# A change to a kernel

A Trainium2 kernel in raw Bass. Each change is traced through the code before it is run; then its result is given, and at the end why.

## The inputs

From the reference program:

~~~python
kernel_name = 'mk_flamingo_gated_d1_seqx_r2_4541a5'
~~~

The reference program's inputs, by name, type and shape:

~~~text
x: float32 [32, 224, 512]
ctx_768: float32 [32, 750, 384]
mask_BxS_bk0: bool [32, 224]
g_xattn: float32 [1]
g_ffn: float32 [1]
L0_xattn_Wq: float32 [512, 512]
L0_xattn_Wkv: float32 [1024, 384]
L0_ffn_w1: float32 [2048, 512]
L0_ffn_b1: float32 [2048]
L0_ffn_w2: float32 [512, 2048]
L0_ffn_b2: float32 [512]
~~~

## The kernel

This version passes the check below. Parts that the changes do not touch are left out, as marked.

~~~python
from contextlib import ExitStack
import concourse.bass as bass
from concourse import mybir
F32, F32R = mybir.dt.float32, mybir.dt.float32r
BF16, F16 = mybir.dt.bfloat16, mybir.dt.float16
I32, U8 = mybir.dt.int32, mybir.dt.uint8
ALU = mybir.AluOpType
ACT = mybir.ActivationFunctionType
AX = mybir.AxisListType
LN_EPS = 1e-5
RMS_EPS = 1e-5
CLIP = 1e-5
LEVELS = 127.0
ROUND = 12582912.0
HALF_BIAS = 1536.0
ROUND_HALF = ROUND + 0x6600
def gated_cross_attention_bit_ffn(nc, x, ctx_t, mask_row, mask_col, g_xattn, g_ffn,
                                  wq_t, wkv_t, w1_t, b1, w2_t, b2, out):
    B, S, D = x.shape
    C, M = ctx_t.shape[1], ctx_t.shape[2]
    F = w1_t.shape[1]
    H = 16
    HD = D // H
    SCALE = HD ** -0.5
    DC, CC, FC = D // 128, C // 128, F // 128
    NBLK = 4
    R = S // NBLK
    HPG = 128 // HD
    NG = H // HPG
    NP = H // 2
    PW = 2 * HD
    RM = R + 1
    RP = 2 * RM
    MJ = 6
    MC = M // MJ
    MH = MJ // 2
    BANK = 512
    SEGS = ((0, BANK), (BANK, M))
    QTR = 8
    NQ = B // QTR
    ROWS = B * S
    NT = ROWS // 128
    NX = 4
    FS = F // BANK
    WP = F // 2
    KH = ((0, M // 2 + 1), (M // 2 + 1, M))
    assert 2 * DC == QTR and DC * F == FC * D and QTR % 2 == 0 and HPG == 4 and NG == 4 and CC == 3
    assert RP <= 128 and MC * MJ == M and NT * 128 == ROWS and NT % NX == 0
    assert (F * D) & (F * D - 1) == 0
    outer = ExitStack()
    with outer:
        def sem(name):
            return outer.enter_context(nc.semaphore(name))
        def allocator(stack):
            return lambda name, shape, dt=F32: stack.enter_context(nc.sbuf_tensor(name, shape, dt))
        attn_d = nc.dram_tensor("attn_rows", [ROWS, D], F32, kind="Internal").ap()
        vmean_d = nc.dram_tensor("vmean_rows", [B, D], F32, kind="Internal").ap()
        x_flat = x.rearrange("b s d -> (b s) d")
        out_flat = out.rearrange("b s d -> (b s) d")
        psum = outer.enter_context(nc.psum_tensor("psum", [128, 8, BANK], F32))
        banks = psum[:].rearrange("p a b -> p (a b)")
        sb = allocator(outer)
        gates = sb("gates", [128, 2])
        ident = sb("ident", [128, 128])
        ident_h = sb("ident_h", [128, 128], F16)
        half = sb("half", [128, 1])
        w_mean = sb("w_mean", [128, 2])
        w_q = sb("w_q", [128, DC * F + FC * D], BF16)
        w1_q = w_q[:, 0:DC * F].rearrange("p (c n) -> p c n", c=DC)
        w2_q = w_q[:, DC * F:].rearrange("p (c n) -> p c n", c=FC)
        phase_a = ExitStack()
        sb = allocator(phase_a)
# ... lines 73 to 102 left out
        rden = sb("rden", [RM, 2 * NP])
# ... lines 104 to 129 left out
        a_gate, a_flag, a_mcol = sem("a_gate"), sem("a_flag"), sem("a_mcol")
# ... lines 131 to 136 left out
        own_ident, own_var, own_dve, own_w, own_o = sem("own_ident"), sem("own_var"), sem("own_dve"), sem("own_w"), sem("own_o")
        met_pe, met_pool, met_sp, met_slow = sem("met_pe"), sem("met_pool"), sem("met_sp"), sem("met_slow")
# ... lines 139 to 153 left out
        ONE = 1
        primed = (a_k, a_kh, a_kl, a_v, a_va, a_vd, a_yh, a_yl, a_y, a_yfree, a_w, a_wuse,
                  a_wsum, a_wmm, a_wmean, a_fill, *last.primed(), *rest.primed())
        RB = NBLK - 1
# ... lines 158 to 186 left out
        def loads_ahead(b):
            return not isinstance(b, int) or b + 2 < B
        def projects_ahead(b):
            return not isinstance(b, int) or b + 1 < B
        def has_part(b):
            return not isinstance(b, int) or b >= 0
        def more_pairs(t, n):
            return not isinstance(t, int) or 2 * (t + n) < B
        def rows(t, b, k, n=1):
            return t[bass.ds(b * S + k * R, n * R), :]
        def one_row(t):
            return t.rearrange("(a n) -> a n", a=1)
        with nc.Block() as block:
# ... lines 200 to 477 left out
            def _(dve):
# ... lines 479 to 503 left out
                def moments(p, n, arrived):
                    dve.wait_ge(p.x, arrived)
                    dve.bn_stats(x_stats[:], xa[:]).then_inc(own_dve, 1)
                    dve.wait_ge(own_dve, 1)
                    dve.bn_aggr(x_mv[:], x_stats[:]).then_inc(p.mv, 1)
                    dve.sem_clear(own_dve)
                def normalise(p, n, col):
                    at_ = slice(col, col + 1) if isinstance(col, int) else bass.ds(col, 1)
                    dve.wait_ge(p.rstd, n + 1 + ONE)
                    dve.tensor_tensor(x_keep[:], x_rstd[:], mcol[:, at_], ALU.mult).then_inc(own_dve, 1)
                    dve.wait_ge(own_dve, 1)
                    dve.tensor_scalar(xa[:], xa[:], x_mv[:, 0:1], x_keep[:], ALU.subtract, ALU.mult).then_inc(p.xn, 1)
                    dve.sem_clear(own_dve)
# ... lines 517 to 523 left out
                def negated_max(p, n0, g, e):
                    i = 2 * g + e
                    dve.wait_ge(p.s, n0 + (i + 1))
                    dve.tensor_reduce(nmax[:, i:i + 1], ps_score[e][0:RP], AX.X, ALU.max, negate=True).then_inc(p.max, 1)
# ... lines 528 to 545 left out
                def divided(p, n, stored):
                    dve.wait_ge(p.rows, n + 1 + ONE)
                    dve.reciprocal(rden[:], ps_den).then_inc(own_dve, 1)
                    dve.wait_ge(own_dve, 1)
                    dve.wait_ge(p.st, stored)
                    dve.tensor_tensor(attn[:].rearrange("p (m e d) -> p m e d", m=NP, e=2),
                                      ps_rows.rearrange("p (m e d) -> p m e d", m=NP, e=2),
                                      rden[:].rearrange("p (e m a) -> p m e a", e=2, a=1).to_broadcast([RM, NP, 2, HD]),
                                      ALU.mult).then_inc(p.on, 1)
                    dve.sem_clear(own_dve)
                def weights(b, late):
# ... lines 557 to 567 left out
                    dve.wait_ge(own_w, 2)
                    dve.tensor_scalar(out_, w_part[:], ROUND, 1.0, ALU.subtract, ALU.mult).then_inc(a_wuse, 1)
                    dve.sem_clear(own_w)
                moments(last, 0, 32 + ONE)
                normalise(last, 0, RB)
                def even(b, t, late):
# ... lines 574 to 776 left out
                def sums(p):
                    for e in range(2):
                        mm = pe.matmul(ps_den[:, NP * e:NP * e + NP], ident[0:RP, RM * e:RM * e + RM], den[:],
                                       start=True, stop=True)
                    mm.then_inc(p.rows, 1)
# ... lines 782 to 1010 left out
        sb = allocator(phase_b)
        round_col = sb("round_col", [128, 2])
        w_gated = sb("w_gated", [128, 1])
        b1_row = sb("b1_row", [128, F])
        b2_row = sb("b2_row", [128, D])
        b2_gated = sb("b2_gated", [128, D])
        xb, ab = sb("xb", [128, NX, D]), sb("ab", [128, NX, D])
        x1 = sb("x1", [128, NX, D])
        x1b = sb("x1b", [128, 2, D])
        xc = sb("xc", [128, 2, D])
        x_st, x_mv2 = sb("x_st", [128, 6]), sb("x_mv2", [128, 2, 2])
        cols = sb("cols", [128, 2, 16])
        xq = sb("xq", [128, 2, D])
        xq_t = sb("xq_t", [128, 2, DC * 128], BF16)
        hid = sb("hid", [128, 2, F])
        junk = sb("junk", [128, F], BF16)
        hq = sb("hq", [128, 2, F])
        hq_t = sb("hq_t", [128, 2, FC * 128], BF16)
        yo = sb("yo", [128, 2, D])
        (NEGM, FVAR, FAC, XMAX, XCLIP, XINV, XS, XDEQ, HSS, HMS, HR, HMAX, HCLIP, HINV, HS, HDEQ) = range(16)
        halves = psum[:].bitcast(F16)
        ps_ht = [halves[:, 4 + g, :] for g in range(2)]
        ps_y = psum[:, 6, :]
        ps_x = halves[:, 7, 0:DC * 128]
        b_bias = sem("b_bias")
        b_ld = [sem(f"b_ld{i}") for i in range(NX)]
        b_st = [sem(f"b_st{i}") for i in range(2)]
        b_const, b_wg, b_b2 = sem("b_const"), sem("b_wg"), sem("b_b2")
        t_x1, t_x1b = sem("t_x1"), sem("t_x1b")
        t_mv, t_fac, t_xc, t_xq = sem("t_mv"), sem("t_fac"), sem("t_xc"), sem("t_xq")
        t_xt, t_xe, t_h, t_he = sem("t_xt"), sem("t_xe"), sem("t_h"), sem("t_he")
        t_g, t_ss, t_ms, t_hr, t_hs = sem("t_g"), sem("t_ss"), sem("t_ms"), sem("t_hr"), sem("t_hs")
        t_hq, t_ht, t_ha, t_hd = sem("t_hq"), sem("t_ht"), sem("t_ha"), sem("t_hd")
        t_y, t_ye, t_yo = sem("t_y"), sem("t_ye"), sem("t_yo")
        own_ab, own_fac, own_st, own_cols = sem("own_ab"), sem("own_fac"), sem("own_st"), sem("own_cols")
        def exists(k):
            return not isinstance(k, int) or 0 <= k < NT
        def is_step(s, n):
            return isinstance(s, int) and s == n
        def run_steps(eng, step):
            full = (NT - 2) // NX
            for s in range(-2, NX):
                step(s, s, 0)
            with eng.Fori(1, full) as u:
                for j in range(NX):
                    step(eng.snap(u * NX + j), j, u)
            for s in range(full * NX, NT + 2):
                step(s, s - full * NX, full)
        with nc.Block() as block:
            @block.sync
            def _(sp):
                def load(k, slot):
                    sp.dma_start(xb[:, slot, :], x_flat[bass.ds(k * 128, 128), :]).then_inc(b_ld[slot], 16)
                    sp.dma_start(ab[:, slot, :], attn_d[bass.ds(k * 128, 128), :]).then_inc(b_ld[slot], 16)
                def store(k, half_):
                    sp.wait_ge(t_yo, k + 1)
                    sp.dma_start(out_flat[bass.ds(k * 128, 128), :], yo[:, half_, :]).then_inc(b_st[half_], 16)
                load(0, 0)
                load(1, 1)
                sp.dma_start(b1_row[:], one_row(b1).to_broadcast([128, F])).then_inc(b_bias, 16)
                sp.dma_start(b2_row[:], one_row(b2).to_broadcast([128, D])).then_inc(b_bias, 16)
                for k in range(2, NX):
                    load(k, k)
                with sp.Fori(1, NT // NX) as u:
                    for j in range(NX):
                        sp.wait_ge(t_x1, u * NX + j - NX + 1)
                        load(u * NX + j, j)
                        store(u * NX + j - NX, j % 2)
                for k in range(NT - NX, NT):
                    store(k, k % 2)
                sp.wait_ge(b_st[0], 16 * (NT // 2))
                sp.wait_ge(b_st[1], 16 * (NT // 2))
            @block.gpsimd
            def _(pool):
                pool.memset(round_col[:, 0:1], ROUND).then_inc(b_const, 1)
                pool.memset(round_col[:, 1:2], ROUND_HALF).then_inc(b_const, 1)
                def step(s, j, u):
                    if is_step(s, 0):
                        pool.wait_ge(b_bias, 32)
                        pool.tensor_scalar(b2_gated[:], b2_row[:], gates[:, 1:2], 1.0, ALU.mult, ALU.mult).then_inc(b_b2, 1)
                        pool.wait_ge(b_b2, 1)
                    def result():
                        if exists(s - 2):
                            pool.wait_ge(t_ye, s - 1)
                            pool.wait_ge(t_x1b, s - 1)
                            pool.tensor_tensor(yo[:, j % 2, :], yo[:, j % 2, :], x1b[:, j % 2, :], ALU.add).then_inc(t_yo, 1)
                    k = s + 2
                    if not exists(k):
                        result()
                    if exists(k):
                        slot, c = (j + 2) % NX, cols[:, j % 2, :]
                        pool.wait_ge(b_ld[slot], 32 * (u + (j + 2) // NX + 1))
                        pool.sem_inc(met_pool, 1)
                        if exists(k - NX):
                            pool.wait_ge(t_x1b, k - NX + 1)
                            pool.sem_inc(met_pool, 1)
                        pool.tensor_scalar(ab[:, slot, :], ab[:, slot, :], gates[:, 0:1], 1.0, ALU.mult, ALU.mult).then_inc(own_ab, 1)
                        pool.wait_ge(own_ab, 1)
                        pool.tensor_tensor(x1[:, slot, :], xb[:, slot, :], ab[:, slot, :], ALU.add).then_inc(t_x1, 1)
                        pool.sem_clear(own_ab)
                        result()
                        pool.wait_ge(t_mv, k + 1)
                        pool.sem_inc(met_pool, 1)
                        pool.tensor_scalar(c[:, FVAR:FVAR + 1], x_mv2[:, j % 2, 1:2], 1.0 + RMS_EPS, LN_EPS * RMS_EPS,
                                           ALU.mult, ALU.add).then_inc(own_fac, 1)
                        pool.wait_ge(own_fac, 1)
                        pool.tensor_tensor(c[:, FAC:FAC + 1], c[:, FVAR:FVAR + 1], half[:], ALU.pow).then_inc(t_fac, 1)
                        pool.sem_clear(own_fac)
                        if exists(s):
                            pool.wait_ge(t_xq, s + 1)
                            pool.sem_inc(met_pool, 1)
                        pool.tensor_scalar(xc[:, j % 2, :], x1[:, slot, :], c[:, NEGM:NEGM + 1], 1.0, ALU.add, ALU.mult).then_inc(t_xc, 1)
                    if exists(s):
                        c = cols[:, j % 2, :]
                        pool.wait_ge(t_ms, s + 1)
                        pool.tensor_tensor(c[:, HR:HR + 1], c[:, HMS:HMS + 1], half[:], ALU.pow).then_inc(t_hr, 1)
                        pool.wait_ge(t_xq, s + 1)
                        if exists(s - 2):
                            pool.wait_ge(t_yo, s - 1)
                        pool.tensor_tensor(x1b[:, j % 2, :], x1[:, j % NX, :], b2_gated[:], ALU.add).then_inc(t_x1b, 1)
                run_steps(pool, step)
            @block.scalar
            def _(act):
                act.wait_ge(b_const, 2)
                def step(s, j, u):
                    c = cols[:, j % 2, :]
                    if exists(s):
                        for i in range(FS):
                            seg = hid[:, j % 2, BANK * i:BANK * i + BANK]
                            act.wait_ge(t_he, FS * s + (i + 1))
                            act.activation(seg, seg, ACT.Gelu).then_inc(t_g, 1)
                    if exists(s - 1):
                        act.wait_ge(t_ht, 2 * s)
                        act.activation(hq_t[:, (j - 1) % 2, F // 2:], ps_ht[1], ACT.Copy, bias=-HALF_BIAS).then_inc(t_ha, 1)
                    if exists(s):
                        act.wait_ge(t_g, FS * s + FS)
                        if exists(s - 1):
                            act.wait_ge(t_ss, s)
                        act.activation(junk[:], hid[:, j % 2, :], ACT.Square, accum_out=c[:, HSS:HSS + 1]).then_inc(t_ss, 1)
                    if exists(s - 1):
                        p = (j - 1) % 2
                        act.wait_ge(t_y, s)
                        if exists(s - 3):
                            act.wait_ge(b_st[p], 16 * (2 * u + (j - 3) // 2 + 1))
                        act.activation(yo[:, p, :], ps_y, ACT.Copy, scale=cols[:, p, HDEQ:HDEQ + 1]).then_inc(t_ye, 1)
                    if exists(s):
                        act.wait_ge(t_hs, s + 1)
                        act.activation(hq[:, j % 2, :], hid[:, j % 2, :], ACT.Identity, scale=c[:, HS:HS + 1],
                                       bias=round_col[:, 1:2]).then_inc(t_hq, 1)
                run_steps(act, step)
            @block.vector
            def _(dve):
                dve.tensor_tensor(w_gated[:], w_mean[:, 1:2], gates[:, 1:2], ALU.mult).then_inc(b_wg, 1)
                dve.wait_ge(b_wg, 1)
                def step(s, j, u):
                    c, slot = cols[:, j % 2, :], (j + 2) % NX
                    hidden, ahead = exists(s), exists(s + 2)
                    if is_step(s, 0):
                        dve.wait_ge(b_bias, 32)
                    if hidden:
                        if exists(s - 2):
                            dve.wait_ge(t_hq, s - 1)
                        for i in range(FS):
                            dve.wait_ge(t_h, FS * s + (i + 1))
                            n = slice(BANK * i, BANK * i + BANK)
                            dve.scalar_tensor_tensor(out=hid[:, j % 2, n], in0=psum[:, i, :], scalar=c[:, XDEQ:XDEQ + 1],
                                                     in1=b1_row[:, n], op0=ALU.mult, op1=ALU.add).then_inc(t_he, 1)
                    if exists(s + 1):
                        dve.wait_ge(t_xt, s + 2)
                        dve.tensor_scalar(xq_t[:, (j + 1) % 2, :], ps_x, HALF_BIAS, 1.0, ALU.subtract, ALU.mult).then_inc(t_xe, 1)
                    if exists(s - 1):
                        dve.wait_ge(t_ht, 2 * s - 1)
                        dve.tensor_scalar(hq_t[:, (j - 1) % 2, 0:F // 2], ps_ht[0], HALF_BIAS, 1.0,
                                          ALU.subtract, ALU.mult).then_inc(t_hd, 1)
                    if ahead:
                        dve.wait_ge(t_x1, s + 3)
                        dve.bn_stats(x_st[:], x1[:, slot, :]).then_inc(own_st, 1)
                        dve.wait_ge(own_st, 1)
                        dve.bn_aggr(x_mv2[:, j % 2, :], x_st[:]).then_inc(own_st, 1)
                        dve.wait_ge(own_st, 2)
                        dve.tensor_scalar(c[:, NEGM:NEGM + 1], x_mv2[:, j % 2, 0:1], -1.0, None, ALU.mult).then_inc(t_mv, 1)
                        dve.sem_clear(own_st)
                    if hidden:
                        dve.wait_ge(t_g, FS * s + FS)
                        dve.tensor_reduce(c[:, HMAX:HMAX + 1], hid[:, j % 2, :], AX.X, ALU.max,
                                          apply_absolute_value=True).then_inc(own_cols, 1)
                        dve.wait_ge(t_ss, s + 1)
                        dve.tensor_scalar(c[:, HMS:HMS + 1], c[:, HSS:HSS + 1], 1.0 / F, RMS_EPS, ALU.mult, ALU.add).then_inc(t_ms, 1)
                    h = 1 if hidden else 0
                    x = 1 if ahead else 0
                    if ahead:
                        dve.wait_ge(t_xc, s + 3)
                        dve.tensor_reduce(c[:, XMAX:XMAX + 1], xc[:, j % 2, :], AX.X, ALU.max,
                                          apply_absolute_value=True).then_inc(own_cols, 1)
                    if hidden:
                        dve.wait_ge(t_hr, s + 1)
                        dve.wait_ge(own_cols, h)
                        dve.tensor_scalar(c[:, HCLIP:HCLIP + 1], c[:, HMAX:HMAX + 1], c[:, HR:HR + 1], CLIP,
                                          ALU.mult, ALU.max).then_inc(own_cols, 1)
                    if ahead:
                        dve.wait_ge(t_fac, s + 3)
                        dve.wait_ge(own_cols, h + x)
                        dve.tensor_scalar(c[:, XCLIP:XCLIP + 1], c[:, XMAX:XMAX + 1], c[:, FAC:FAC + 1], CLIP,
                                          ALU.mult, ALU.max).then_inc(own_cols, 1)
                    if hidden:
                        dve.wait_ge(own_cols, h + x + h)
                        dve.reciprocal(c[:, HINV:HINV + 1], c[:, HCLIP:HCLIP + 1]).then_inc(own_cols, 1)
                    if ahead:
                        dve.wait_ge(own_cols, 2 * (h + x))
                        dve.reciprocal(c[:, XINV:XINV + 1], c[:, XCLIP:XCLIP + 1]).then_inc(own_cols, 1)
                    if hidden:
                        dve.tensor_scalar(c[:, HDEQ:HDEQ + 1], c[:, HCLIP:HCLIP + 1], 1.0 / LEVELS, w_gated[:], ALU.mult, ALU.mult)
                        dve.wait_ge(own_cols, 2 * (h + x) + h)
                        dve.tensor_scalar(c[:, HS:HS + 1], c[:, HINV:HINV + 1], LEVELS, c[:, HR:HR + 1], ALU.mult, ALU.mult).then_inc(t_hs, 1)
                    if ahead:
                        dve.wait_ge(own_cols, 3 * (h + x))
                        dve.tensor_scalar(c[:, XS:XS + 1], c[:, XINV:XINV + 1], LEVELS, c[:, FAC:FAC + 1],
                                          ALU.mult, ALU.mult).then_inc(own_cols, 1)
                        dve.tensor_scalar(c[:, XDEQ:XDEQ + 1], c[:, XCLIP:XCLIP + 1], 1.0 / LEVELS, w_mean[:, 0:1],
                                          ALU.mult, ALU.mult).then_inc(own_cols, 1)
                        if exists(s):
                            dve.wait_ge(t_xt, s + 1)
                        dve.wait_ge(own_cols, 3 * (h + x) + 1)
                        dve.tensor_scalar(xq[:, j % 2, :], xc[:, j % 2, :], c[:, XS:XS + 1], ROUND_HALF, ALU.mult, ALU.add).then_inc(t_xq, 1)
                        dve.wait_ge(own_cols, 3 * (h + x) + 2)
                    if hidden or ahead:
                        dve.sem_clear(own_cols)
                run_steps(dve, step)
            @block.tensor
            def _(pe):
                def low_halves(t, n):
                    return t.bitcast(F16).rearrange("p (n e) -> p n e", e=2)[:, 128 * n:128 * n + 128, 0]
                def step(s, j, u):
                    if exists(s):
                        pe.wait_ge(t_xe, s + 1)
                        for i in range(FS):
                            if exists(s - 1):
                                pe.wait_ge(t_he, FS * s + (i + 1 - FS))
                            for c in range(DC):
                                mm = pe.matmul(psum[:, i, :], xq_t[:, j % 2, 128 * c:128 * c + 128],
                                               w1_q[:, c, BANK * i:BANK * i + BANK], start=(c == 0), stop=(c == DC - 1))
                            mm.then_inc(t_h, 1)
                    if exists(s + 1):
                        pe.wait_ge(t_xq, s + 2)
                        if exists(s):
                            pe.wait_ge(t_xe, s + 1)
                        for c in range(DC):
                            mm = pe.transpose(ps_x[:, 128 * c:128 * c + 128], low_halves(xq[:, (j + 1) % 2, :], c), ident_h[:])
                        mm.then_inc(t_xt, 1)
                    if exists(s - 1):
                        p = (j - 1) % 2
                        pe.wait_ge(t_hq, s)
                        for g in range(2):
                            if exists(s - 2):
                                pe.wait_ge((t_hd, t_ha)[g], s - 1)
                            for c in range(FC // 2):
                                mm = pe.transpose(ps_ht[g][:, 128 * c:128 * c + 128],
                                                  low_halves(hq[:, p, :], FC // 2 * g + c), ident_h[:])
                            mm.then_inc(t_ht, 1)
                        if exists(s - 2):
                            pe.wait_ge(t_ye, s - 1)
                        for c in range(FC):
                            if c == 0:
                                pe.wait_ge(t_hd, s)
                            if c == FC // 2:
                                pe.wait_ge(t_ha, s)
                            mm = pe.matmul(ps_y, hq_t[:, p, 128 * c:128 * c + 128], w2_q[:, c, :],
                                           start=(c == 0), stop=(c == FC - 1))
                        mm.then_inc(t_y, 1)
                run_steps(pe, step)
_LAUNCH = ("x", "ctx_t", "mask_row", "mask_col", "g_xattn", "g_ffn", "wq_t", "wkv_t", "w1_t", "b1", "w2_t", "b2")
def kernel(x, ctx_768, mask_BxS_bk0, g_xattn, g_ffn, L0_xattn_Wq, L0_xattn_Wkv,
# ... lines 1283 to 1295 left out
    for name in _LAUNCH:
        a = np.ascontiguousarray(laid_out[name])
        arrays["in_" + name] = a
        args.append(nc.dram_tensor("in_" + name, a.shape, mybir.dt.from_np(a.dtype), kind="ExternalInput").ap())
    out = nc.dram_tensor("out_rows", x.shape, F32, kind="ExternalOutput").ap()
# ... lines 1301 to 1304 left out
~~~

## The check

Each version is built for the chip and then run in the instruction-level simulator with its race detector on. The run must end, and the outputs must be finite and agree with the reference within bounds. A version can fail by a data race, a semaphore race, a deadlock, NaN or inf, wrong values, a read of memory that it has not written, or a refusal by the build. The simulator fills memory that was never written with NaN and refuses most reads of bytes that still belong to an earlier tile.

## Change 1, to the kernel above

~~~diff
--- before.py
+++ after.py
@@ -41,11 +41,11 @@
     ROWS = B * S
     NT = ROWS // 128
     NX = 4
-    FS = F // BANK
+    FU = F // 2
     WP = F // 2
     KH = ((0, M // 2 + 1), (M // 2 + 1, M))
     assert 2 * DC == QTR and DC * F == FC * D and QTR % 2 == 0 and HPG == 4 and NG == 4 and CC == 3
-    assert RP <= 128 and MC * MJ == M and NT * 128 == ROWS and NT % NX == 0
+    assert RP <= 128 and MC * MJ == M and NT * 128 == ROWS and NT % NX == 0 and FU == 2 * BANK
     assert (F * D) & (F * D - 1) == 0
     outer = ExitStack()
     with outer:
@@ -547,6 +547,8 @@
                     dve.wait_ge(p.rows, n + 1 + ONE)
                     dve.reciprocal(rden[:], ps_den).then_inc(own_dve, 1)
                     dve.wait_ge(own_dve, 1)
+                    dve.tensor_scalar(rden[:], rden[:], gates[0:RM, 0:1], 1.0, ALU.mult, ALU.mult).then_inc(own_dve, 1)
+                    dve.wait_ge(own_dve, 2)
                     dve.wait_ge(p.st, stored)
                     dve.tensor_tensor(attn[:].rearrange("p (m e d) -> p m e d", m=NP, e=2),
                                       ps_rows.rearrange("p (m e d) -> p m e d", m=NP, e=2),
@@ -570,6 +572,7 @@
                     dve.sem_clear(own_w)
                 moments(last, 0, 32 + ONE)
                 normalise(last, 0, RB)
+                dve.wait_ge(a_gate, 1)
                 def even(b, t, late):
                     n0, n1, m = b * NP + ONE, b * (2 * NP) + ONE, b + 1
                     negated_max(last, n0, 0, 0)
@@ -1009,17 +1012,18 @@
         phase_b = ExitStack()
         outer.enter_context(phase_b)
         sb = allocator(phase_b)
-        round_col = sb("round_col", [128, 2])
+        round_col = sb("round_col", [128, 1])
         w_gated = sb("w_gated", [128, 1])
+        gelu_in, bias_out = sb("gelu_in", [128, 1]), sb("bias_out", [128, 1])
         b1_row = sb("b1_row", [128, F])
         b2_row = sb("b2_row", [128, D])
         b2_gated = sb("b2_gated", [128, D])
         xb, ab = sb("xb", [128, NX, D]), sb("ab", [128, NX, D])
         x1 = sb("x1", [128, NX, D])
-        x1b = sb("x1b", [128, 2, D])
+        x1b = sb("x1b", [128, NX, D])
         xc = sb("xc", [128, 2, D])
-        x_st, x_mv2 = sb("x_st", [128, 6]), sb("x_mv2", [128, 2, 2])
-        cols = sb("cols", [128, 2, 16])
+        x_st, x_mv2 = sb("x_st", [128, 2, 6]), sb("x_mv2", [128, 2, 2])
+        cols = sb("cols", [128, NX, 16])
         xq = sb("xq", [128, 2, D])
         xq_t = sb("xq_t", [128, 2, DC * 128], BF16)
         hid = sb("hid", [128, 2, F])
@@ -1027,35 +1031,33 @@
         hq = sb("hq", [128, 2, F])
         hq_t = sb("hq_t", [128, 2, FC * 128], BF16)
         yo = sb("yo", [128, 2, D])
-        (NEGM, FVAR, FAC, XMAX, XCLIP, XINV, XS, XDEQ, HSS, HMS, HR, HMAX, HCLIP, HINV, HS, HDEQ) = range(16)
+        (FVAR, FAC, XMAX, XCLIP, XINV, XS, HSS, HMS, HR, HMAX, HCLIP, HINV, HS, HDEQ) = range(14)
         halves = psum[:].bitcast(F16)
+        ps_h = [banks[:, FU * i:FU * i + FU] for i in range(2)]
         ps_ht = [halves[:, 4 + g, :] for g in range(2)]
         ps_y = psum[:, 6, :]
         ps_x = halves[:, 7, 0:DC * 128]
         b_bias = sem("b_bias")
         b_ld = [sem(f"b_ld{i}") for i in range(NX)]
         b_st = [sem(f"b_st{i}") for i in range(2)]
-        b_const, b_wg, b_b2 = sem("b_const"), sem("b_wg"), sem("b_b2")
+        b_const, b_wg, b_b1, b_b2 = sem("b_const"), sem("b_wg"), sem("b_b1"), sem("b_b2")
         t_x1, t_x1b = sem("t_x1"), sem("t_x1b")
-        t_mv, t_fac, t_xc, t_xq = sem("t_mv"), sem("t_fac"), sem("t_xc"), sem("t_xq")
+        t_mv, t_fac, t_xc, t_xs, t_xq = sem("t_mv"), sem("t_fac"), sem("t_xc"), sem("t_xs"), sem("t_xq")
         t_xt, t_xe, t_h, t_he = sem("t_xt"), sem("t_xe"), sem("t_h"), sem("t_he")
-        t_g, t_ss, t_ms, t_hr, t_hs = sem("t_g"), sem("t_ss"), sem("t_ms"), sem("t_hr"), sem("t_hs")
+        t_g, t_ss, t_hr, t_max, t_hs = sem("t_g"), sem("t_ss"), sem("t_hr"), sem("t_max"), sem("t_hs")
         t_hq, t_ht, t_ha, t_hd = sem("t_hq"), sem("t_ht"), sem("t_ha"), sem("t_hd")
         t_y, t_ye, t_yo = sem("t_y"), sem("t_ye"), sem("t_yo")
-        own_ab, own_fac, own_st, own_cols = sem("own_ab"), sem("own_fac"), sem("own_st"), sem("own_cols")
+        own_fac, own_ms, own_st, own_h, own_x = sem("own_fac"), sem("own_ms"), sem("own_st"), sem("own_h"), sem("own_x")
         def exists(k):
             return not isinstance(k, int) or 0 <= k < NT
-        def is_step(s, n):
-            return isinstance(s, int) and s == n
         def run_steps(eng, step):
-            full = (NT - 2) // NX
-            for s in range(-2, NX):
-                step(s, s, 0)
-            with eng.Fori(1, full) as u:
+            for s in range(-3, NX):
+                step(s, s % NX, 0)
+            with eng.Fori(1, NT // NX - 1) as u:
                 for j in range(NX):
                     step(eng.snap(u * NX + j), j, u)
-            for s in range(full * NX, NT + 2):
-                step(s, s - full * NX, full)
+            for s in range(NT - NX, NT + 4):
+                step(s, s % NX, s // NX)
         with nc.Block() as block:
             @block.sync
             def _(sp):
@@ -1082,173 +1084,204 @@
                 sp.wait_ge(b_st[1], 16 * (NT // 2))
             @block.gpsimd
             def _(pool):
-                pool.memset(round_col[:, 0:1], ROUND).then_inc(b_const, 1)
-                pool.memset(round_col[:, 1:2], ROUND_HALF).then_inc(b_const, 1)
+                pool.memset(round_col[:], ROUND_HALF).then_inc(b_const, 1)
+                def sums(s, j, u):
+                    k = s + 3
+                    slot = (j + 3) % NX
+                    pool.wait_ge(b_ld[slot], 32 * (u + (j + 3) // NX + 1) if not isinstance(s, int) else 32 * (k // NX + 1))
+                    pool.sem_inc(met_pool, 1)
+                    if exists(k - NX):
+                        pool.wait_ge(t_x1b, k - NX + 1)
+                        pool.wait_ge(t_xc, k - NX + 1)
+                        pool.sem_inc(met_pool, 1)
+                    pool.tensor_tensor(x1[:, slot, :], xb[:, slot, :], ab[:, slot, :], ALU.add).then_inc(t_x1, 1)
                 def step(s, j, u):
-                    if is_step(s, 0):
+                    if isinstance(s, int) and s == 0:
                         pool.wait_ge(b_bias, 32)
                         pool.tensor_scalar(b2_gated[:], b2_row[:], gates[:, 1:2], 1.0, ALU.mult, ALU.mult).then_inc(b_b2, 1)
                         pool.wait_ge(b_b2, 1)
-                    def result():
-                        if exists(s - 2):
-                            pool.wait_ge(t_ye, s - 1)
-                            pool.wait_ge(t_x1b, s - 1)
-                            pool.tensor_tensor(yo[:, j % 2, :], yo[:, j % 2, :], x1b[:, j % 2, :], ALU.add).then_inc(t_yo, 1)
+                    k = s - 1
+                    if exists(k):
+                        c = cols[:, (j - 1) % NX, :]
+                        pool.wait_ge(t_ss, k + 1)
+                        pool.sem_inc(met_pool, 1)
+                        pool.tensor_scalar(c[:, HMS:HMS + 1], c[:, HSS:HSS + 1], 1.0 / F, RMS_EPS, ALU.mult, ALU.add).then_inc(own_ms, 1)
+                        pool.wait_ge(own_ms, 1)
+                        pool.tensor_tensor(c[:, HR:HR + 1], c[:, HMS:HMS + 1], half[:], ALU.pow).then_inc(t_hr, 1)
+                        pool.sem_clear(own_ms)
+                    if exists(s):
+                        if exists(s - NX):
+                            pool.wait_ge(t_yo, s - NX + 1)
+                            pool.sem_inc(met_pool, 1)
+                        pool.wait_ge(t_x1, s + 1)
+                        pool.sem_inc(met_pool, 1)
+                        pool.tensor_tensor(x1b[:, j % NX, :], x1[:, j % NX, :], b2_gated[:], ALU.add).then_inc(t_x1b, 1)
+                    k = s - 3
+                    if exists(k):
+                        half_, slot = (j - 3) % 2, (j - 3) % NX
+                        pool.wait_ge(t_ye, k + 1)
+                        pool.wait_ge(t_x1b, k + 1)
+                        pool.sem_inc(met_pool, 1)
+                        pool.tensor_tensor(yo[:, half_, :], yo[:, half_, :], x1b[:, slot, :], ALU.add).then_inc(t_yo, 1)
                     k = s + 2
-                    if not exists(k):
-                        result()
                     if exists(k):
-                        slot, c = (j + 2) % NX, cols[:, j % 2, :]
-                        pool.wait_ge(b_ld[slot], 32 * (u + (j + 2) // NX + 1))
+                        slot, c, h = (j + 2) % NX, cols[:, (j + 2) % NX, :], j % 2
+                        pool.wait_ge(t_mv, k + 1)
+                        if exists(k - 2):
+                            pool.wait_ge(t_xq, k - 1)
                         pool.sem_inc(met_pool, 1)
-                        if exists(k - NX):
-                            pool.wait_ge(t_x1b, k - NX + 1)
-                            pool.sem_inc(met_pool, 1)
-                        pool.tensor_scalar(ab[:, slot, :], ab[:, slot, :], gates[:, 0:1], 1.0, ALU.mult, ALU.mult).then_inc(own_ab, 1)
-                        pool.wait_ge(own_ab, 1)
-                        pool.tensor_tensor(x1[:, slot, :], xb[:, slot, :], ab[:, slot, :], ALU.add).then_inc(t_x1, 1)
-                        pool.sem_clear(own_ab)
-                        result()
-                        pool.wait_ge(t_mv, k + 1)
-                        pool.sem_inc(met_pool, 1)
-                        pool.tensor_scalar(c[:, FVAR:FVAR + 1], x_mv2[:, j % 2, 1:2], 1.0 + RMS_EPS, LN_EPS * RMS_EPS,
+                        pool.tensor_scalar(xc[:, h, :], x1[:, slot, :], x_mv2[:, h, 0:1], 1.0, ALU.subtract, ALU.mult).then_inc(t_xc, 1)
+                        pool.tensor_scalar(c[:, FVAR:FVAR + 1], x_mv2[:, h, 1:2], 1.0 + RMS_EPS, LN_EPS * RMS_EPS,
                                            ALU.mult, ALU.add).then_inc(own_fac, 1)
                         pool.wait_ge(own_fac, 1)
                         pool.tensor_tensor(c[:, FAC:FAC + 1], c[:, FVAR:FVAR + 1], half[:], ALU.pow).then_inc(t_fac, 1)
                         pool.sem_clear(own_fac)
-                        if exists(s):
-                            pool.wait_ge(t_xq, s + 1)
-                            pool.sem_inc(met_pool, 1)
-                        pool.tensor_scalar(xc[:, j % 2, :], x1[:, slot, :], c[:, NEGM:NEGM + 1], 1.0, ALU.add, ALU.mult).then_inc(t_xc, 1)
-                    if exists(s):
-                        c = cols[:, j % 2, :]
-                        pool.wait_ge(t_ms, s + 1)
-                        pool.tensor_tensor(c[:, HR:HR + 1], c[:, HMS:HMS + 1], half[:], ALU.pow).then_inc(t_hr, 1)
-                        pool.wait_ge(t_xq, s + 1)
-                        if exists(s - 2):
-                            pool.wait_ge(t_yo, s - 1)
-                        pool.tensor_tensor(x1b[:, j % 2, :], x1[:, j % NX, :], b2_gated[:], ALU.add).then_inc(t_x1b, 1)
+                    if exists(s + 3):
+                        sums(s, j, u)
+                    if exists(k):
+                        pool.wait_ge(t_xs, k + 1)
+                        if exists(k - 2):
+                            pool.wait_ge(t_xt, k - 1)
+                        pool.sem_inc(met_pool, 1)
+                        pool.tensor_scalar(xq[:, h, :], xc[:, h, :], c[:, XS:XS + 1], ROUND_HALF, ALU.mult, ALU.add).then_inc(t_xq, 1)
                 run_steps(pool, step)
             @block.scalar
             def _(act):
-                act.wait_ge(b_const, 2)
+                act.wait_ge(b_const, 1)
+                act.wait_ge(b_wg, 3)
                 def step(s, j, u):
-                    c = cols[:, j % 2, :]
+                    k = s - 2
+                    if exists(k):
+                        act.wait_ge(t_ht, 2 * k + 2)
+                        if exists(k - 2):
+                            act.wait_ge(t_y, k - 1)
+                        act.activation(hq_t[:, j % 2, F // 2:], ps_ht[1], ACT.Copy, bias=-HALF_BIAS).then_inc(t_ha, 1)
+                    k = s - 3
+                    if exists(k):
+                        half_, c = (j - 3) % 2, cols[:, (j - 3) % NX, :]
+                        act.wait_ge(t_y, k + 1)
+                        if exists(k - 2):
+                            act.wait_ge(b_st[half_], 16 * (k // 2) if isinstance(s, int) else 16 * (2 * u + (j - 3) // 2))
+                        act.activation(yo[:, half_, :], ps_y, ACT.Copy, scale=c[:, HDEQ:HDEQ + 1]).then_inc(t_ye, 1)
+                    k = s - 1
+                    if exists(k):
+                        h, c = (j - 1) % 2, cols[:, (j - 1) % NX, :]
+                        act.wait_ge(t_hs, k + 1)
+                        if exists(k - 2):
+                            act.wait_ge(t_ht, 2 * (k - 2) + 2)
+                        act.activation(hq[:, h, :], hid[:, h, :], ACT.Identity, scale=c[:, HS:HS + 1],
+                                       bias=round_col[:]).then_inc(t_hq, 1)
                     if exists(s):
-                        for i in range(FS):
-                            seg = hid[:, j % 2, BANK * i:BANK * i + BANK]
-                            act.wait_ge(t_he, FS * s + (i + 1))
-                            act.activation(seg, seg, ACT.Gelu).then_inc(t_g, 1)
-                    if exists(s - 1):
-                        act.wait_ge(t_ht, 2 * s)
-                        act.activation(hq_t[:, (j - 1) % 2, F // 2:], ps_ht[1], ACT.Copy, bias=-HALF_BIAS).then_inc(t_ha, 1)
-                    if exists(s):
-                        act.wait_ge(t_g, FS * s + FS)
+                        for i in range(2):
+                            seg = hid[:, j % 2, FU * i:FU * i + FU]
+                            act.wait_ge(t_he, 2 * s + i + 1)
+                            act.activation(seg, seg, ACT.Gelu, scale=gelu_in[:, 0:1]).then_inc(t_g, 1)
+                        act.wait_ge(t_g, 2 * s + 2)
                         if exists(s - 1):
                             act.wait_ge(t_ss, s)
-                        act.activation(junk[:], hid[:, j % 2, :], ACT.Square, accum_out=c[:, HSS:HSS + 1]).then_inc(t_ss, 1)
-                    if exists(s - 1):
-                        p = (j - 1) % 2
-                        act.wait_ge(t_y, s)
-                        if exists(s - 3):
-                            act.wait_ge(b_st[p], 16 * (2 * u + (j - 3) // 2 + 1))
-                        act.activation(yo[:, p, :], ps_y, ACT.Copy, scale=cols[:, p, HDEQ:HDEQ + 1]).then_inc(t_ye, 1)
-                    if exists(s):
-                        act.wait_ge(t_hs, s + 1)
-                        act.activation(hq[:, j % 2, :], hid[:, j % 2, :], ACT.Identity, scale=c[:, HS:HS + 1],
-                                       bias=round_col[:, 1:2]).then_inc(t_hq, 1)
+                        act.activation(junk[:], hid[:, j % 2, :], ACT.Square,
+                                       accum_out=cols[:, j % NX, HSS:HSS + 1]).then_inc(t_ss, 1)
                 run_steps(act, step)
             @block.vector
             def _(dve):
+                dve.reciprocal(bias_out[:], w_mean[:, 0:1]).then_inc(b_wg, 1)
                 dve.tensor_tensor(w_gated[:], w_mean[:, 1:2], gates[:, 1:2], ALU.mult).then_inc(b_wg, 1)
-                dve.wait_ge(b_wg, 1)
+                dve.tensor_scalar(gelu_in[:], w_mean[:, 0:1], 1.0 / LEVELS, 1.0, ALU.mult, ALU.mult).then_inc(b_wg, 1)
+                dve.wait_ge(b_wg, 3)
+                def moments(s, j):
+                    k, slot, h = s + 2, (j + 2) % NX, j % 2
+                    dve.wait_ge(t_x1, k + 1)
+                    dve.bn_stats(x_st[:, h, :], x1[:, slot, :]).then_inc(own_st, 1)
+                    dve.wait_ge(own_st, 1)
+                    dve.bn_aggr(x_mv2[:, h, :], x_st[:, h, :]).then_inc(t_mv, 1)
+                    dve.sem_clear(own_st)
                 def step(s, j, u):
-                    c, slot = cols[:, j % 2, :], (j + 2) % NX
-                    hidden, ahead = exists(s), exists(s + 2)
-                    if is_step(s, 0):
+                    if isinstance(s, int) and s == 0:
                         dve.wait_ge(b_bias, 32)
-                    if hidden:
+                        dve.tensor_scalar(b1_row[:], b1_row[:], bias_out[:], LEVELS, ALU.mult, ALU.mult).then_inc(b_b1, 1)
+                        dve.wait_ge(b_b1, 1)
+                    k = s - 2
+                    if exists(k):
+                        dve.wait_ge(t_ht, 2 * k + 1)
+                        if exists(k - 2):
+                            dve.wait_ge(t_y, k - 1)
+                        dve.tensor_scalar(hq_t[:, j % 2, 0:F // 2], ps_ht[0], HALF_BIAS, 1.0,
+                                          ALU.subtract, ALU.mult).then_inc(t_hd, 1)
+                    k = s - 1
+                    if exists(k):
+                        c = cols[:, (j - 1) % NX, :]
+                        dve.wait_ge(t_hr, k + 1)
+                        dve.wait_ge(t_max, k + 1)
+                        dve.tensor_scalar(c[:, HCLIP:HCLIP + 1], c[:, HMAX:HMAX + 1], c[:, HR:HR + 1], CLIP,
+                                          ALU.mult, ALU.max).then_inc(own_h, 1)
+                        dve.wait_ge(own_h, 1)
+                        dve.reciprocal(c[:, HINV:HINV + 1], c[:, HCLIP:HCLIP + 1]).then_inc(own_h, 1)
+                        dve.tensor_scalar(c[:, HDEQ:HDEQ + 1], c[:, HCLIP:HCLIP + 1], 1.0 / LEVELS, w_gated[:],
+                                          ALU.mult, ALU.mult).then_inc(own_h, 1)
+                        dve.wait_ge(own_h, 3)
+                        dve.tensor_scalar(c[:, HS:HS + 1], c[:, HINV:HINV + 1], LEVELS, c[:, HR:HR + 1],
+                                          ALU.mult, ALU.mult).then_inc(t_hs, 1)
+                        dve.sem_clear(own_h)
+                    if exists(s + 2):
+                        moments(s, j)
+                    if exists(s):
+                        c = cols[:, j % NX, :]
                         if exists(s - 2):
                             dve.wait_ge(t_hq, s - 1)
-                        for i in range(FS):
-                            dve.wait_ge(t_h, FS * s + (i + 1))
-                            n = slice(BANK * i, BANK * i + BANK)
-                            dve.scalar_tensor_tensor(out=hid[:, j % 2, n], in0=psum[:, i, :], scalar=c[:, XDEQ:XDEQ + 1],
+                        for i in range(2):
+                            n = slice(FU * i, FU * i + FU)
+                            dve.wait_ge(t_h, 2 * s + i + 1)
+                            dve.scalar_tensor_tensor(out=hid[:, j % 2, n], in0=ps_h[i], scalar=c[:, XCLIP:XCLIP + 1],
                                                      in1=b1_row[:, n], op0=ALU.mult, op1=ALU.add).then_inc(t_he, 1)
                     if exists(s + 1):
                         dve.wait_ge(t_xt, s + 2)
                         dve.tensor_scalar(xq_t[:, (j + 1) % 2, :], ps_x, HALF_BIAS, 1.0, ALU.subtract, ALU.mult).then_inc(t_xe, 1)
-                    if exists(s - 1):
-                        dve.wait_ge(t_ht, 2 * s - 1)
-                        dve.tensor_scalar(hq_t[:, (j - 1) % 2, 0:F // 2], ps_ht[0], HALF_BIAS, 1.0,
-                                          ALU.subtract, ALU.mult).then_inc(t_hd, 1)
-                    if ahead:
-                        dve.wait_ge(t_x1, s + 3)
-                        dve.bn_stats(x_st[:], x1[:, slot, :]).then_inc(own_st, 1)
-                        dve.wait_ge(own_st, 1)
-                        dve.bn_aggr(x_mv2[:, j % 2, :], x_st[:]).then_inc(own_st, 1)
-                        dve.wait_ge(own_st, 2)
-                        dve.tensor_scalar(c[:, NEGM:NEGM + 1], x_mv2[:, j % 2, 0:1], -1.0, None, ALU.mult).then_inc(t_mv, 1)
-                        dve.sem_clear(own_st)
-                    if hidden:
-                        dve.wait_ge(t_g, FS * s + FS)
-                        dve.tensor_reduce(c[:, HMAX:HMAX + 1], hid[:, j % 2, :], AX.X, ALU.max,
-                                          apply_absolute_value=True).then_inc(own_cols, 1)
-                        dve.wait_ge(t_ss, s + 1)
-                        dve.tensor_scalar(c[:, HMS:HMS + 1], c[:, HSS:HSS + 1], 1.0 / F, RMS_EPS, ALU.mult, ALU.add).then_inc(t_ms, 1)
-                    h = 1 if hidden else 0
-                    x = 1 if ahead else 0
-                    if ahead:
-                        dve.wait_ge(t_xc, s + 3)
+                    k = s + 2
+                    if exists(k):
+                        c = cols[:, (j + 2) % NX, :]
+                        dve.wait_ge(t_xc, k + 1)
                         dve.tensor_reduce(c[:, XMAX:XMAX + 1], xc[:, j % 2, :], AX.X, ALU.max,
-                                          apply_absolute_value=True).then_inc(own_cols, 1)
-                    if hidden:
-                        dve.wait_ge(t_hr, s + 1)
-                        dve.wait_ge(own_cols, h)
-                        dve.tensor_scalar(c[:, HCLIP:HCLIP + 1], c[:, HMAX:HMAX + 1], c[:, HR:HR + 1], CLIP,
-                                          ALU.mult, ALU.max).then_inc(own_cols, 1)
-                    if ahead:
-                        dve.wait_ge(t_fac, s + 3)
-                        dve.wait_ge(own_cols, h + x)
+                                          apply_absolute_value=True).then_inc(own_x, 1)
+                        dve.wait_ge(t_fac, k + 1)
+                        dve.wait_ge(own_x, 1)
                         dve.tensor_scalar(c[:, XCLIP:XCLIP + 1], c[:, XMAX:XMAX + 1], c[:, FAC:FAC + 1], CLIP,
-                                          ALU.mult, ALU.max).then_inc(own_cols, 1)
-                    if hidden:
-                        dve.wait_ge(own_cols, h + x + h)
-                        dve.reciprocal(c[:, HINV:HINV + 1], c[:, HCLIP:HCLIP + 1]).then_inc(own_cols, 1)
-                    if ahead:
-                        dve.wait_ge(own_cols, 2 * (h + x))
-                        dve.reciprocal(c[:, XINV:XINV + 1], c[:, XCLIP:XCLIP + 1]).then_inc(own_cols, 1)
-                    if hidden:
-                        dve.tensor_scalar(c[:, HDEQ:HDEQ + 1], c[:, HCLIP:HCLIP + 1], 1.0 / LEVELS, w_gated[:], ALU.mult, ALU.mult)
-                        dve.wait_ge(own_cols, 2 * (h + x) + h)
-                        dve.tensor_scalar(c[:, HS:HS + 1], c[:, HINV:HINV + 1], LEVELS, c[:, HR:HR + 1], ALU.mult, ALU.mult).then_inc(t_hs, 1)
-                    if ahead:
-                        dve.wait_ge(own_cols, 3 * (h + x))
+                                          ALU.mult, ALU.max).then_inc(own_x, 1)
+                        dve.wait_ge(own_x, 2)
+                        dve.reciprocal(c[:, XINV:XINV + 1], c[:, XCLIP:XCLIP + 1]).then_inc(own_x, 1)
+                        dve.wait_ge(own_x, 3)
                         dve.tensor_scalar(c[:, XS:XS + 1], c[:, XINV:XINV + 1], LEVELS, c[:, FAC:FAC + 1],
-                                          ALU.mult, ALU.mult).then_inc(own_cols, 1)
-                        dve.tensor_scalar(c[:, XDEQ:XDEQ + 1], c[:, XCLIP:XCLIP + 1], 1.0 / LEVELS, w_mean[:, 0:1],
-                                          ALU.mult, ALU.mult).then_inc(own_cols, 1)
-                        if exists(s):
-                            dve.wait_ge(t_xt, s + 1)
-                        dve.wait_ge(own_cols, 3 * (h + x) + 1)
-                        dve.tensor_scalar(xq[:, j % 2, :], xc[:, j % 2, :], c[:, XS:XS + 1], ROUND_HALF, ALU.mult, ALU.add).then_inc(t_xq, 1)
-                        dve.wait_ge(own_cols, 3 * (h + x) + 2)
-                    if hidden or ahead:
-                        dve.sem_clear(own_cols)
+                                          ALU.mult, ALU.mult).then_inc(t_xs, 1)
+                        dve.sem_clear(own_x)
+                    if exists(s):
+                        dve.wait_ge(t_g, 2 * s + 2)
+                        dve.tensor_reduce(cols[:, j % NX, HMAX:HMAX + 1], hid[:, j % 2, :], AX.X, ALU.max,
+                                          apply_absolute_value=True).then_inc(t_max, 1)
                 run_steps(dve, step)
             @block.tensor
             def _(pe):
                 def low_halves(t, n):
                     return t.bitcast(F16).rearrange("p (n e) -> p n e", e=2)[:, 128 * n:128 * n + 128, 0]
                 def step(s, j, u):
+                    k = s - 2
+                    if exists(k):
+                        pe.wait_ge(t_hq, k + 1)
+                        for g in range(2):
+                            if exists(k - 1):
+                                pe.wait_ge((t_hd, t_ha)[g], k)
+                            for c in range(FC // 2):
+                                mm = pe.transpose(ps_ht[g][:, 128 * c:128 * c + 128],
+                                                  low_halves(hq[:, j % 2, :], FC // 2 * g + c), ident_h[:])
+                            mm.then_inc(t_ht, 1)
                     if exists(s):
                         pe.wait_ge(t_xe, s + 1)
-                        for i in range(FS):
+                        for i in range(2):
                             if exists(s - 1):
-                                pe.wait_ge(t_he, FS * s + (i + 1 - FS))
-                            for c in range(DC):
-                                mm = pe.matmul(psum[:, i, :], xq_t[:, j % 2, 128 * c:128 * c + 128],
-                                               w1_q[:, c, BANK * i:BANK * i + BANK], start=(c == 0), stop=(c == DC - 1))
+                                pe.wait_ge(t_he, 2 * (s - 1) + i + 1)
+                            for o in range(2):
+                                at_ = FU * i + BANK * o
+                                for c in range(DC):
+                                    mm = pe.matmul(ps_h[i][:, BANK * o:BANK * o + BANK], xq_t[:, j % 2, 128 * c:128 * c + 128],
+                                                   w1_q[:, c, at_:at_ + BANK], start=(c == 0), stop=(c == DC - 1))
                             mm.then_inc(t_h, 1)
                     if exists(s + 1):
                         pe.wait_ge(t_xq, s + 2)
@@ -1257,24 +1290,16 @@
                         for c in range(DC):
                             mm = pe.transpose(ps_x[:, 128 * c:128 * c + 128], low_halves(xq[:, (j + 1) % 2, :], c), ident_h[:])
                         mm.then_inc(t_xt, 1)
-                    if exists(s - 1):
-                        p = (j - 1) % 2
-                        pe.wait_ge(t_hq, s)
-                        for g in range(2):
-                            if exists(s - 2):
-                                pe.wait_ge((t_hd, t_ha)[g], s - 1)
-                            for c in range(FC // 2):
-                                mm = pe.transpose(ps_ht[g][:, 128 * c:128 * c + 128],
-                                                  low_halves(hq[:, p, :], FC // 2 * g + c), ident_h[:])
-                            mm.then_inc(t_ht, 1)
-                        if exists(s - 2):
-                            pe.wait_ge(t_ye, s - 1)
+                    k = s - 2
+                    if exists(k):
+                        if exists(k - 1):
+                            pe.wait_ge(t_ye, k)
                         for c in range(FC):
                             if c == 0:
-                                pe.wait_ge(t_hd, s)
+                                pe.wait_ge(t_hd, k + 1)
                             if c == FC // 2:
-                                pe.wait_ge(t_ha, s)
-                            mm = pe.matmul(ps_y, hq_t[:, p, 128 * c:128 * c + 128], w2_q[:, c, :],
+                                pe.wait_ge(t_ha, k + 1)
+                            mm = pe.matmul(ps_y, hq_t[:, j % 2, 128 * c:128 * c + 128], w2_q[:, c, :],
                                            start=(c == 0), stop=(c == FC - 1))
                         mm.then_inc(t_y, 1)
                 run_steps(pe, step)
~~~

### Trace

1. The hunks in order.
- Constants: `FS` becomes `FU = F // 2`; the assert `FU == 2 * BANK` fixes FU = 1024, F = 2048. With QTR = 8, DC = 4; `DC * F == FC * D` with FC = 16 gives D = 512.
- `divided`: `rden` is multiplied in place by `gates[0:RM, 0:1]`; `own_dve` goes to 2.
- Phase A vector: a new `dve.wait_ge(a_gate, 1)`.
- Phase B buffers: `round_col` one column, new `gelu_in` and `bias_out`, `x1b` and `cols` NX deep, `x_st` two deep, column names 14.
- PSUM: `ps_h[0]` is banks 0-1 and `ps_h[1]` banks 2-3. `ps_ht` (4, 5), `ps_y` (6) and `ps_x` (7) stay.
- Semaphores: `b_b1`, `t_xs`, `t_max`, `own_ms`, `own_h`, `own_x` added; `own_ab`, `t_ms`, `own_cols` dropped.
- `run_steps`: starts at -3 and ends at NT + 3.
- Sync: no line altered; its text is context only.
- GpSimd: the sum of tile s+3 moves into step s; the `yo` addition for tile s-3 is in step s; `xq` moves here.
- Scalar, vector and tensor: the second half of a tile moves one step later; PE now transposes `hq` of tile s-2 first.

2. `divided`: reciprocal (own_dve 1), wait 1, scale (2), wait 2, then the consumer, then the clear. Each same-engine read after write has a wait. Both operands of the scale are in SBUF, with a [RM, 1] pointer. Is `gates` filled? `a_gate` is waited for at the start, and its increments are in left-out lines; nothing is claimed about them. Removing the `ab` scaling in phase B matches moving the gate into `rden`.

3. Constants of phase B. `bias_out` = 1/w_mean, and `b1_row` becomes b1·127/w_mean; hidden = psum·XCLIP + that; Gelu scales by `gelu_in` = w_mean/127. The product is psum·XCLIP·w_mean/127 + b1, the old XDEQ form. All three `b_wg` increments come before both waits of 3. Scalar waits for it before its first Gelu.

4. PSUM shape. Each `ps_h[i]` is 1024 fp32, two banks. Each matmul writes `BANK * o:BANK * o + BANK`, 512 columns, hence one bank, with its own `start`. The vector read spans two banks; the Trainium skill's page on advanced details says that one instruction may read multiple PSUM banks. `t_h` is incremented on the last matmul of the pair, and the PSUM page says that matmuls complete in program order. Banks 0-1 are rewritten only after `t_he >= 2 * (s - 1) + 1`. That closes.

5. `cols` and `x_mv2`. Vector's `bn_aggr` of tile 2 rewrites half 0 of `x_mv2`, which GpSimd read for tile 0 in `xc` and FVAR. Vector waited on `t_xc >= 1` and `t_fac >= 1` while it handled tile 0 (step -2), before step 0; and `t_fac` follows `own_fac`, which covers the FVAR read. HDEQ for Scalar: `own_h` reaches 3 before the HS instruction, whose completion gives `t_hs`. No gap here.

6. `x1` slot reuse: `sums` for tile 4 writes slot 0 after `t_x1b >= 1` and `t_xc >= 1`. Vector's `bn_stats` of tile 0 precedes `bn_aggr`, which gives `t_mv`, which precedes `xc`. Every reader of the old tile is covered.

7. Now the loads. Sync's loop for i = u·4 + j is: `sp.wait_ge(t_x1, i - NX + 1)`, `load(i)`, then `store(i - NX)`, and `store` begins with `sp.wait_ge(t_yo, k + 1)`. So load(i) is behind store(i - 5) on the same sequencer. Does the new GpSimd order still supply `t_yo` early enough? Trips by hand:
- Tiles 0 to 3 are loaded before the loop.
- i = 4: `t_x1 >= 1`, load(4), then store(0), which waits for `t_yo >= 1`.
- i = 5: reached only after that wait passes.

8. GpSimd's trips, in code order.
- s = -3: `sums` of tile 0. s = -2: `xc` of tile 0, `sums` of tile 1, `xq` of tile 0. s = -1: the same for tiles 1 and 2.
- s = 0: `b2_gated`, `x1b` of tile 0, `xc` of 2, `sums` of 3, `xq` of 2.
- s = 1: HR of tile 0, `x1b` of 1, `xc` of 3, `sums` of 4. The last needs b_ld[0] = 32 * (4 // 4 + 1) = 64; load(4) stands before store(0), so it arrives. Then `xq` of 3.
- s = 2: HR of tile 1, `x1b` of 2; `k = s - 3` = -1, so no `yo` addition; `xc` of 4; then `sums` of tile 5 waits for b_ld[1] >= 32 * (5 // 4 + 1) = 64.
- s = 3: the first `yo` addition, k = 0, the first increment of `t_yo`.

9. Can b_ld[1] reach 64 at s = 2? load(1) gives 32. load(5) gives the other 32, and Sync issues it only past store(0), which waits for `t_yo >= 1`. The only instruction with `.then_inc(t_yo, 1)` is GpSimd's addition, first reached at s = 3, behind the wait at s = 2. GpSimd waits for Sync and Sync waits for GpSimd. Does tile 5 exist? `NT % NX == 0`, and the prologue followed by the range from NT - NX makes sense only with NT at least 8, so `exists(5)` holds.

10. Did the earlier order escape this? There step s summed tile s+2, behind store(s - 3); the addition for tile s-3 had run in step s-1. Moving the sum one tile ahead and the addition one step later removes that room; Sync's order was left. No timing matters: both engines are stopped by their own in-order waits.

11. Remaining places, briefly. `hq` of tile k waits `t_ht` of k-2, `hq_t` halves wait `t_y` of k-2, and `ps_y` is rewritten after `t_ye >= k`. `xq_t` of tile s+1 is written by Vector after `t_xt >= s + 2`, and PE issues that transpose after the matmuls of tile s, so the readers of the other buffer have finished. Scalar's `b_st` for tile 2 needs 16, that of store(0). None of these is met wrong before step 2.

12. Weighing. The circle between `sp.wait_ge(t_yo, 1)` and GpSimd's wait for `b_ld[1] >= 64` is certain on every schedule. No race, illegal operand or unwritten read was found ahead of it in the printed lines. The forecast is that the run stops in phase B with engines waiting on each other.

Verdict before the run: it deadlocks (chance of passing: 3 in 100).

### Result

The version deadlocked.

~~~text
DeadlockException: Deadlock detected!
simulate(): machine quiescent with 5 timeline(s) still parked — deadlock:
  Core 0: PL waits for SP, SP waits for PL.
  The program has branches, so an instruction said to be still to come may never run.
  Core 0: PL is stuck at I-6092 (EventSemaphore, just before kernel.py:1097): b_ld1 (Sem180) is 32 and must be >= 64. SP I-5932 (DMACopy, kernel.py:1065) would add 16, but comes 4 instructions after I-8153, where SP is stuck; 1 more instruction would add to it.
  Core 0: SP is stuck at I-8153 (FusedRegOps, just before kernel.py:1069): t_yo (Sem211) is 0 and must be >= 1. PL I-6113 (TensorTensor, kernel.py:1125) would add 1, but comes 12 instructions after I-6092, where PL is stuck; 11 more instructions would add to it.
  Core 0: ACT is stuck at I-6442 (EventSemaphore, just before kernel.py:1172): t_hs (Sem204) is 2 and must be >= 3. DVE I-6806 (TensorScalarPtr, kernel.py:1222) would add 1, but comes 4 instructions after I-6800, where DVE is stuck; 9 more instructions would add to it.
  Core 0: PE is stuck at I-7316 (EventSemaphore, just before kernel.py:1291): t_xq (Sem195) is 4 and must be >= 5. PL I-6100 (TensorScalarPtr, kernel.py:1146) would add 1, but comes 4 instructions after I-6092, where PL is stuck; 7 more instructions would add to it.
  Core 0: DVE is stuck at I-6800 (EventSemaphore, just before kernel.py:1215): t_hr (Sem202) is 2 and must be >= 3. PL I-6105 (TensorTensor, kernel.py:1110) would add 1, but comes 7 instructions after I-6092, where PL is stuck; 9 more instructions would add to it.
~~~

## Trying a fix

Step 9 found it: PL's `b_ld1` stays at 32 of 64, while SP's `t_yo` stays at 0 of 1. The repair must free load(5) from store(0). Delaying Sync's stores by `NX` more tiles does so and keeps GpSimd's new order.

~~~diff
--- before.py
+++ after.py
@@ -1074,10 +1074,13 @@
                 for k in range(2, NX):
                     load(k, k)
-                with sp.Fori(1, NT // NX) as u:
+                for k in range(NX, 2 * NX):
+                    sp.wait_ge(t_x1, k - NX + 1)
+                    load(k, k - NX)
+                with sp.Fori(2, NT // NX) as u:
                     for j in range(NX):
                         sp.wait_ge(t_x1, u * NX + j - NX + 1)
                         load(u * NX + j, j)
-                        store(u * NX + j - NX, j % 2)
-                for k in range(NT - NX, NT):
+                        store(u * NX + j - 2 * NX, j % 2)
+                for k in range(NT - 2 * NX, NT):
                     store(k, k % 2)
                 sp.wait_ge(b_st[0], 16 * (NT // 2))
~~~

Load i now follows store(i - 9), whose addition GpSimd runs at step i - 6, before summing tile i at step i - 3. The new risk is Scalar's `b_st` wait: tile k needs store(k - 2), issued after load(k + 6), which needs only the sum of tile k + 2, made at step k - 1. The loop has as many trips as `run_steps`, and the tail stores the last eight tiles. A race hidden by the deadlock remains possible. Chance of passing: 85 in 100.

The patched version passed the check.

The pass confirms that Sync's stores were a place to mend: a cure, with GpSimd's new order kept, though the patched version was not run on a chip. It gives up early stores: store(i - 8) now waits behind load(i). The forecast's "needs only the sum of tile k + 2" is false: load(k + 6) also stands behind store(k - 3), and for the last tiles there is no such load. The try's "must free load(5) from store(0)" holds only while GpSimd's new order is kept: the passing kernel too has load(5) behind store(0).

## Why change 1 failed

Where two in-order streams feed each other, no wait may need an increment that stands behind a wait of the other stream which itself needs an increment behind the first wait. The rule comes from the program order of Sync and GpSimd.

The Sync lines that closed the circle also stand in the passing kernel: there step s summed tile s+2, and `result()` had added tile s-3 in step s-1.

By the code, no other engine's stream increments the two semaphores, so a chip would hang too (not run).

The trace in hindsight. The forecast was right, and steps 7 to 9 decided it: their trips match the message. Step 10's account of the older order recounts correctly. Step 1's "one step later" is loose, since Scalar's copy into `yo` moves from tile s-1 to tile s-3, two steps. Step 2 left open who increments `a_gate` and fills `gates`, as those lines are left out. The patched version keeps all the other changes and differs only in Sync, so the simulator accepts the gate moved into `rden`, the 14 column names of `cols` (still 16 columns wide) and the two-bank reads of `ps_h`. That tile 5 exists, inferred in step 9, is confirmed by GpSimd's being stuck on its load.

To carry over. When a pipelined engine's consumption of a load moves earlier or its production of a result moves later, recount the queue that interleaves loads with stores: the store ahead of each load must wait only for a result made ahead of the wait for that load.
